# A change to a kernel

A Trainium2 kernel in raw Bass. Each change is traced through the code before it is run; then its result is given, and at the end why.

## The inputs

From the reference program:

~~~python
kernel_name = 'mk_seq_postln_d1_jaxref_r8_c4c50a'
~~~

The reference program's inputs, by name, type and shape:

~~~text
L0_attn_x: float32 [2, 1024, 256]
L0_attn_w_aq: float32 [4, 4, 256, 128]
L0_attn_w_ak: float32 [4, 256, 128]
L0_attn_w_av: float32 [4, 256, 128]
L0_attn_w_ao: float32 [4, 4, 128, 256]
L0_ffn_gate_w: float32 [256, 64]
L0_ffn_bias: float32 [64]
L0_ffn_w_gate: float32 [64, 256, 96]
L0_ffn_w_up: float32 [64, 256, 96]
L0_ffn_w_down: float32 [64, 96, 256]
L0_ffn_ws_gate: float32 [256, 96]
L0_ffn_ws_up: float32 [256, 96]
L0_ffn_ws_down: float32 [96, 256]
~~~

## The kernel

This version passes the check below. Parts that the changes do not touch are left out, as marked.

~~~python
from contextlib import ExitStack
import numpy as np
import concourse.bass as bass
from concourse import mybir
ALU = mybir.AluOpType
ACT = mybir.ActivationFunctionType
AX_X = mybir.AxisListType.X
F32 = mybir.dt.float32
F32R = mybir.dt.float32r
BF16 = mybir.dt.bfloat16
U32 = mybir.dt.uint32
P = 128
B, T, M = 2, 1024, 256
G, H, D = 4, 4, 128
NT = T // P
TILES = B * NT
MC = M // P
HD = H * D
NEG = -1e30
EPS = 1e-5
E, K, F = 64, 6, 96
EG, KG = 8, 4
# ... lines 23 to 42 stand in the diff
POOL_TILES = range(4, NT)
BLOCKS = ["K", "V", 0, 1, 2, 3]
# ... lines 45 to 81 left out
def schedule():
# ... lines 83 to 98 left out
    def scale(n):
        if scaled_first(n // H):
            seq.append(("scale", n))
# ... lines 102 to 106 left out
        for step, ahead, heads in BETWEEN:
# ... lines 108 to 114 left out
    for n in range(HEADS):
# ... lines 116 to 131 left out
        before = n - late
# ... lines 133 to 140 left out
        if (g, h) == (1, 2):
            drain(i * G)
# ... lines 143 to 165 left out
PT_AT = {s[1:]: n for n, s in enumerate(s for s in SEQ if s[0] == "ptrans")}
PT_ALL = len(PT_AT)
# ... lines 168 to 171 left out
QKT_AT = {s[1:]: n for n, s in enumerate(s for s in SEQ if s[0] == "qkt")}
assert [s[1:] for s in SEQ if s[0] == "qkt"] == list(ROPE_AT)
# ... lines 174 to 181 stand in the diff
        def sb(name, shape, dt, where=ctx):
            return where.enter_context(nc.sbuf_tensor(name, shape, dt))
        def sem(name):
            return ctx.enter_context(nc.semaphore(name))
        ident = sb("ident", [P, P], F32)
        ident_bf = sb("ident_bf", [P, P], BF16)
        causal_bf = sb("causal_bf", [P, P], BF16)
        before_bf = sb("before_bf", [P, P], BF16)
# ... lines 190 to 199 stand in the diff
        taken = sb("taken", [P, E], BF16)
        wr_hi = sb("wr_hi", [P, MC, 256], F32R)
        wr_lo = sb("wr_lo", [P, MC, 256], F32R)
        wsd_hi = sb("wsd_hi", [F, M], F32R)
        wsd_lo = sb("wsd_lo", [F, M], F32R)
# ... lines 205 to 218 stand in the diff
        xt_hi = sb("xt_hi", [P, MC, P], F32R, att)
        xt_lo = sb("xt_lo", [P, MC, P], F32R, att)
        q_cos = sb("q_cos", [P, H, 2, D // 2], F32, att)
        q_sin = sb("q_sin", [P, H, 2, D // 2], F32, att)
        q_rot = sb("q_rot", [P, H, 2, D // 2], F32, att)
        neg_max = sb("neg_max", [P, 8], F32, att)
# ... lines 225 to 231 stand in the diff
        mean_var = sb("mean_var", [P, 2], F32, att)
        var_eps = sb("var_eps", [P, 1], F32, att)
# ... lines 234 to 240 left out
        z_sb = sb("z_sb", [P, M], F32, att)
# ... lines 242 to 260 left out
        pos6 = sb("pos6", [P, K], F32, att)
        over = sb("over", [P, K], F32, att)
# ... lines 263 to 295 stand in the diff
        const_ready = sem("const_ready")
        ident_ready = sem("ident_ready")
        pool_own = sem("pool_own")
# ... lines 299 to 304 left out
        whi_ready = [sem(f"whi_ready{n}") for n in range(6)]
        wlo_ready = [sem(f"wlo_ready{n}") for n in range(6)]
# ... lines 307 to 316 stand in the diff
        x_loaded = [sem(f"x_loaded{n}") for n in range(XB)]
# ... lines 318 to 324 left out
        scores_ready = sem("scores_ready")
        max_ready = sem("max_ready")
        probs_ready = sem("probs_ready")
        ptrans_ready = sem("ptrans_ready")
        pv_done = sem("pv_done")
# ... lines 330 to 344 left out
        z_stored = sem("z_stored")
        chose_ready = sem("chose_ready")
        count_ready = sem("count_ready")
        placed = sem("placed")
# ... lines 349 to 374 stand in the diff
            start = 512 * (n // 2 % 2) if few else 0
            return slice(start, start + blocks(n // H) * P)
# ... lines 377 to 384 stand in the diff
        w_lo_f = w_lo[:, :, :, :, :].rearrange("p n h c d -> p n (h c d)")
        raw_r = ot[:, 0, :].rearrange("p (c n) -> p c n", c=MC)
# ... lines 387 to 391 left out
        def reader(ins, step):
            ins.then_inc(ring_read[PLACE[step][0]], 1)
        def bank(step):
            return ring[:, PLACE[step][0], :]
# ... lines 396 to 403 stand in the diff
                sp.dma_start(x_sb[:, i % XB, :], xf[i * P:(i + 1) * P, :]).then_inc(x_loaded[i % XB], 16)
            load_x(0)
            for name in BLOCKS_IN_TURN:
# ... lines 407 to 409 left out
                sp.dma_start(w_raw[:, n, :].rearrange("p (h y) -> p h y", h=H),
                             src.rearrange("h (p c) d -> p h (c d)", c=MC)).then_inc(w_loaded[n], 16)
# ... lines 412 to 416 left out
            sp.dma_start(raw_r[:, :, 0:E], gate_w.rearrange("(p c) e -> p c e", c=MC)).then_inc(wr_loaded, 16)
            sp.dma_start(raw_r[:, :, E:E + F], ws_gate.rearrange("(p c) e -> p c e", c=MC)).then_inc(wr_loaded, 16)
            sp.dma_start(raw_r[:, :, E + F:], ws_up.rearrange("(p c) e -> p c e", c=MC)).then_inc(wr_loaded, 16)
            sp.dma_start(raw_d, ws_down).then_inc(wsd_loaded, 16)
# ... lines 421 to 423 left out
            sp.dma_start(wo[:, :, :], w_ao.rearrange("g h d m -> d (g h) m")).then_inc(wo_loaded, 16)
            sp.wait_ge(const_ready, 1)
# ... lines 426 to 442 stand in the diff
                    if i >= XB:
                        sp.wait_ge(var_ready, i - XB + 1)
# ... lines 445 to 492 stand in the diff
            def link(ins):
                own[0] += 1
                ins.then_inc(pool_own, 1)
                pool.wait_ge(pool_own, own[0])
            link(pool.memset(ident[:, :], 0.0))
            link(pool.affine_select(out=ident[:, :], in_=ident[:, :], compare_op=ALU.not_equal, fill=1.0, base=0,
# ... lines 499 to 504 stand in the diff
            link(pool.affine_select(out=causal_bf[:, :], in_=causal_bf[:, :], compare_op=ALU.is_ge, fill=NEG, base=0,
                                    pattern=[[-1, P]], channel_multiplier=1))
            link(pool.memset(before_bf[:, :], 0.0))
            link(pool.affine_select(out=before_bf[:, :], in_=before_bf[:, :], compare_op=ALU.is_ge, fill=1.0, base=0,
                                    pattern=[[-1, P]], channel_multiplier=1))
            link(pool.memset(ones_bf[:, :], 1.0))
            link(pool.memset(minus_half[:, :], -0.5))
            link(pool.memset(taken[:, :], 0.0))
# ... lines 513 to 525 stand in the diff
                    read(pool, s)
# ... lines 527 to 537 left out
                if s[0] == "outproj":
                    pool.wait_ge(var_ready, s[1] + 1)
                    pool.tensor_tensor(rstd[:, :], var_eps[:, :], minus_half[:, :], ALU.pow).then_inc(rstd_ready, 1)
                if s[0] == "place":
# ... lines 542 to 545 left out
                    for k in range(K):
                        pool.indirect_dma_start(
# ... lines 548 to 581 stand in the diff
                return act.activation(hi, raw, ACT.Copy)
            for s in SEQ:
# ... lines 584 to 599 left out
                if kind == "proj" and s[2] == "V":
                    act.wait_ge(proj_ready, PROJ_AT[s[1:]] + 1)
                    if s[1] == NT:
                        act.wait_ge(pv_done, PT_ALL // B)
# ... lines 604 to 624 left out
                if kind == "exp":
# ... lines 626 to 631 left out
                    else:
                        act.wait_ge(ptrans_ready, PT_AT[(u - 2, blocks(u - 2) - 1)] + 1)
                        if not scaled_first(u - 2):
                            act.wait_ge(inv_ready, INV_AT[u - 2] + 1)
                    act.activation(probs[:, u % 2, h, 0:blocks(u) * P], s_ps[:, n % 2, score_cols(n)], ACT.Exp,
                                   bias=neg_max[:, n % 8:n % 8 + 1],
                                   accum_out=row_sum[:, u % 2, h:h + 1]).then_inc(probs_ready, 1)
                if kind == "ptrans":
                    n = PT_AT[s[1:]]
                    act.wait_ge(ptrans_ready, n + 1)
                    if n >= PTB:
                        act.wait_ge(pv_done, n - PTB + 1)
# ... lines 644 to 656 left out
                if kind == "rtr":
# ... lines 658 to 660 left out
                    act.activation(sig[:, :], bank(s)[:, 0:E + F], ACT.Exp, scale=-1.0).then_inc(exp_ready, 1)
                if kind == "ht":
                    act.wait_ge(ht_ready, s[1] + 1)
                    if s[1] >= 1:
# ... lines 665 to 720 stand in the diff
                r, turn = PLACE[step]
# ... lines 722 to 724 left out
            for s in SEQ:
# ... lines 726 to 730 left out
                if kind == "xt":
                    i = s[1]
                    pe.wait_ge(x_loaded[i % XB], 16 * (i // XB + 1))
                    xc = x_sb[:, i % XB, :].rearrange("t (p c) -> t c p", c=MC)
                    for c in range(MC):
                        ins = pe.transpose(bank(s)[:, c * P:(c + 1) * P], xc[:, c, :], ident[:, :])
                    ins.then_inc(xt_ready, 1)
                if kind == "proj":
# ... lines 739 to 742 left out
                    for c in range(MC):
                        for xp, wp in PASSES:
                            ins = pe.matmul(bank(s), (xt_hi, xt_lo)[xp][:, c, :], (w_hi, w_lo)[wp][:, n, :, c, :],
                                            start=(c == 0 and xp == wp == 0), stop=(c == MC - 1 and xp == 1))
                    ins.then_inc(proj_ready, 1)
# ... lines 748 to 802 left out
                if kind == "outproj":
# ... lines 804 to 809 left out
                    ins.then_inc(attn_ready, 1)
                if kind == "x1t":
                    i = s[1]
                    pe.wait_ge(x1_ready, i + 1)
                    xc = row[:, i % 2, 0:M].rearrange("t (p c) -> t c p", c=MC)
                    for c in range(MC):
                        ins = pe.transpose(bank(s)[:, c * P:(c + 1) * P], xc[:, c, :], ident[:, :])
                    ins.then_inc(x1t_ready, 1)
                if kind == "rtr":
                    read(pe, ("x1t", s[1]))
                    pe.wait_ge(wmisc_lo_ready, 2)
                    for c in range(MC):
                        for xp, wp in PASSES:
                            ins = pe.matmul(bank(s)[:, 0:E + 2 * F], (x1t_hi, x1t_lo)[xp][:, c, :],
                                            (wr_hi, wr_lo)[wp][:, c, :],
                                            start=(c == 0 and xp == wp == 0), stop=(c == MC - 1 and xp == 1))
                    ins.then_inc(rtr_ready, 1)
                if kind == "ht":
                    read(pe, ("rtr", s[1]))
                    pe.transpose(bank(s)[0:F, 0:P], hid[:, :], ident[:, :]).then_inc(ht_ready, 1)
# ... lines 830 to 834 left out
                if kind == "sd":
                    read(pe, ("ht", s[1]))
                    for n, (hp, wp) in enumerate(PASSES):
                        ins = pe.matmul(bank(s)[:, 0:M], (ht_hi, ht_lo)[hp][:, :], (wsd_hi, wsd_lo)[wp][:, :],
# ... lines 839 to 894 stand in the diff
                return dve.tensor_tensor(lo, raw, hi.bitcast(F32), ALU.subtract)
            links = [0]
            def later(ins):
                links[0] += 1
                ins.then_inc(dve_own, 1)
            def settled():
                dve.wait_ge(dve_own, links[0])
# ... lines 902 to 909 stand in the diff
            for s in SEQ:
# ... lines 911 to 1047 left out
                if kind == "pick" and part == 7:
                    after(dve.tensor_tensor(onehot_s[:, :, :], onehot[:, :, :], wide(sig[:, 0:E], K), ALU.mult))
                    dve.tensor_reduce(top_s[:, :], onehot_s[:, :, :], AX_X, ALU.add).then_inc(picked, 1)
# ... lines 1051 to 1061 left out
                if kind == "sd":
                    i = s[1]
                    dve.wait_ge(sd_ready, i + 1)
                    if i >= 1:
                        dve.wait_ge(z_stored, 16 * i)
                    reader(dve.tensor_tensor(z_sb[:, :], bank(s)[:, 0:M], row[:, i % 2, 0:M], ALU.add), s)
                if kind == "place":
# ... lines 1069 to 1075 left out
                    after(dve.scalar_tensor_tensor(row[:, i % 2, S_AT:S_AT + K], top_atf[:, 0:K], float(HALF),
                                                             pos6[:, :], ALU.mult, ALU.add))
# ... lines 1078 to 1157 stand in the diff
    half = D // 2
    freqs = np.power(10000.0, -np.arange(half) / half).astype(np.float32)
    angles = (np.arange(T, dtype=np.float32)[:, None] * freqs[None, :]).astype(np.float64)
    scale = float(D) ** -0.25
# ... lines 1162 to 1176 left out
~~~

## The check

Each version is built for the chip and then run in the instruction-level simulator with its race detector on. The run must end, and the outputs must be finite and agree with the reference within bounds. A version can fail by a data race, a semaphore race, a deadlock, NaN or inf, wrong values, a read of memory that it has not written, or a refusal by the build. The simulator fills memory that was never written with NaN and refuses most reads of bytes that still belong to an earlier tile.

## Change 1, to the kernel above

~~~diff
--- before.py
+++ after.py
@@ -23,20 +23,23 @@
 SCALE = 2.5
 CAP = 2 * (256 * K // E)
 PAIRS = E // 2
-WB = 8
-ROUNDS = PAIRS // WB
+HOMES = 28
+SLOT_CHUNKS = 4
+PER_CHUNK = PAIRS // SLOT_CHUNKS
 EB = 4
-FB = 4
+TURNS = 2
+TABLES = 2 * TURNS
 HALF = P // 2
 TOKENS = B * T
+TABLE = TOKENS + P
+FINAL = 4
+PER_ROW = TOKENS // P // FINAL
 W_AT, S_AT, T_AT, ROW = M, M + K, M + 2 * K, M + 16
 FAR = 1.0e5
 UNITS = TILES * G
 HEADS = UNITS * H
 PTB = 3
 LAG = 2
-SUM_LINKS = 4
-EXPERT_LINKS = 6
 RING = 3
 XB = 3
 SCALED_FROM = 6
@@ -174,8 +177,7 @@
 def build(nc, x, w_aq, w_ak, w_av, w_ao, gate_w, bias, w_gate, w_up, w_down, ws_gate, ws_up, ws_down,
           rope_cos, rope_sin, out):
     slot_rows = nc.dram_tensor("slot_rows", (E * HALF, ROW), F32, kind="Internal").ap()
-    expert_rows = nc.dram_tensor("expert_rows", (TOKENS * K, M), F32, kind="Internal").ap()
-    z_rows = nc.dram_tensor("z_rows", (TOKENS, M), F32, kind="Internal").ap()
+    sums = nc.dram_tensor("sums", (TABLES * TABLE, M), F32, kind="Internal").ap()
     xf = x.rearrange("b t m -> (b t) m")
     of = out.rearrange("b t m -> (b t) m")
     with ExitStack() as ctx:
@@ -190,10 +192,11 @@
         ones_bf = sb("ones_bf", [P, P], BF16)
         minus_half = sb("minus_half", [P, 1], F32)
         iota_e = sb("iota_e", [P, E], F32)
-        choice_far = sb("choice_far", [P, K], F32)
+        slot_at = sb("slot_at", [P, PAIRS], F32)
+        row_base = sb("row_base", [P, PAIRS], F32)
+        spare = sb("spare", [P, 1], F32)
         pool_cell = sb("pool_cell", [P, 1], F32)
         dve_cell = sb("dve_cell", [P, 1], F32)
-        held = sb("held", [1, FB], F32)
         bias_sb = sb("bias_sb", [P, E], F32)
         blank = sb("blank", [P, ROW], F32)
         token = sb("token", [P, 1], F32)
@@ -205,14 +208,15 @@
         att = ExitStack()
         w_hi = sb("w_hi", [P, 6, H, MC, D], F32R, att)
         w_lo = sb("w_lo", [P, 6, H, MC, D], F32R, att)
-        wo = sb("wo", [P, G * H, M], F32, att)
         kt_hi = sb("kt_hi", [P, G, T], F32R, att)
         kt_lo = sb("kt_lo", [P, G, T], F32R, att)
-        v_sb = sb("v_sb", [P, NT, G * D], F32, att)
+        qt_hi = sb("qt_hi", [P, 2, HD], F32R, att)
+        qt_lo = sb("qt_lo", [P, 2, HD], F32R, att)
         probs = sb("probs", [P, 2, H, T], F32, att)
         pt = sb("pt", [P, PTB, HD], F32, att)
-        qt_hi = sb("qt_hi", [P, 2, HD], F32R, att)
-        qt_lo = sb("qt_lo", [P, 2, HD], F32R, att)
+        v_sb = sb("v_sb", [P, NT, G * D], F32, att)
+        wo = sb("wo", [P, G * H, M], F32, att)
+        ot = sb("ot", [P, G, HD], F32, att)
         cos_sb = sb("cos_sb", [P, NT, D // 2], F32, att)
         sin_sb = sb("sin_sb", [P, NT, D // 2], F32, att)
         x_sb = sb("x_sb", [P, XB, M], F32, att)
@@ -225,7 +229,6 @@
         row_sum = sb("row_sum", [P, 2, H], F32, att)
         inv_sum = sb("inv_sum", [P, 2, H], F32, att)
         inv_row = sb("inv_row", [P, HD], F32, att)
-        ot = sb("ot", [P, G, HD], F32, att)
         row = sb("row", [P, 2, ROW], F32, att)
         y_sb = sb("y_sb", [P, M], F32, att)
         stats = sb("stats", [P, 6], F32, att)
@@ -263,33 +266,28 @@
         slot_u = sb("slot_u", [P, 2, K], U32, att)
         att.close()
         exp = ExitStack()
-        wgu = sb("wgu", [P, WB, 2, 2, MC, F], F32, exp)
-        wdn = sb("wdn", [F, WB, 2, M], F32, exp)
-        srow = sb("srow", [P, WB, ROW], F32, exp)
+        wexp = sb("wexp", [P, HOMES, 2 * 2 * MC * F + 2 * M], F32, exp)
+        srow = sb("srow", [P, PAIRS, ROW], F32, exp)
         sxt = sb("sxt", [P, 2, MC, P], F32, exp)
-        gexp = sb("gexp", [P, F], F32, exp)
-        gsig = sb("gsig", [P, F], F32, exp)
-        gact = sb("gact", [P, F], F32, exp)
+        gsig = sb("gsig", [P, 2, F], F32, exp)
+        gact = sb("gact", [P, 2, F], F32, exp)
+        hid_e = sb("hid_e", [P, 2, F], F32, exp)
         hid_t = sb("hid_t", [F, 2, P], F32, exp)
-        hid_e = sb("hid_e", [P, 2, F], F32, exp)
-        slot_now = sb("slot_now", [P, 1], F32, exp)
-        mine = sb("mine", [P, K], F32, exp)
-        mine_k = sb("mine_k", [P, K], F32, exp)
-        slot_w = sb("slot_w", [P, WB], F32, exp)
-        which = sb("which", [P, 1], F32, exp)
-        goal = sb("goal", [P, 1], F32, exp)
-        goal_u = sb("goal_u", [P, EB], U32, exp)
-        nmr = sb("nmr", [P, FB, 1], F32, exp)
+        mine = sb("mine", [P, PER_CHUNK, K], F32, exp)
+        slot_w = sb("slot_w", [P, PAIRS], F32, exp)
+        goal = sb("goal", [P, PER_CHUNK], F32, exp)
+        goal_u = sb("goal_u", [P, PAIRS], U32, exp)
         erow = sb("erow", [P, EB, M], F32, exp)
-        yk = sb("yk", [P, FB, K, M], F32, exp)
-        zf = sb("zf", [P, FB, M], F32, exp)
-        ysum = sb("ysum", [P, FB, M], F32, exp)
-        fstats = sb("fstats", [P, 6], F32, exp)
-        fmv = sb("fmv", [P, FB, 2], F32, exp)
-        fve = sb("fve", [P, FB, 1], F32, exp)
-        frs = sb("frs", [P, FB, 1], F32, exp)
-        fout = sb("fout", [P, FB, M], F32, exp)
         exp.close()
+        fin = ExitStack()
+        fsum = sb("fsum", [P, FINAL, TABLES, PER_ROW * M], F32, fin)
+        fstats = sb("fstats", [P, PER_ROW, 6], F32, fin)
+        fmv = sb("fmv", [P, FINAL, PER_ROW, 2], F32, fin)
+        fve = sb("fve", [P, FINAL, PER_ROW], F32, fin)
+        frs = sb("frs", [P, FINAL, PER_ROW], F32, fin)
+        nmr = sb("nmr", [P, FINAL, PER_ROW], F32, fin)
+        fout = sb("fout", [P, FINAL, PER_ROW * M], F32, fin)
+        fin.close()
         s_ps = ctx.enter_context(nc.psum_tensor("s_ps", [P, 2, T], F32))
         o_ps = ctx.enter_context(nc.psum_tensor("o_ps", [P, 512], F32))
         ring = ctx.enter_context(nc.psum_tensor("ring", [P, RING, 512], F32))
@@ -307,10 +305,8 @@
         wmisc_hi_ready = sem("wmisc_hi_ready")
         wmisc_lo_ready = sem("wmisc_lo_ready")
         picked = sem("picked")
-        slot_now_ready = sem("slot_now_ready")
         hid_e_ready = sem("hid_e_ready")
         htr_ready = sem("htr_ready")
-        dve_own2 = sem("dve_own2")
         blank_stored = sem("blank_stored")
         experts_blank = sem("experts_blank")
         attention_left = sem("attention_left")
@@ -349,26 +345,26 @@
         scattered = [sem(f"scattered{n}") for n in range(2)]
         stood = sem("stood")
         dve_own = sem("dve_own")
-        experts_loaded = [sem(f"experts_loaded{n}") for n in range(WB)]
-        srow_loaded = [sem(f"srow_loaded{n}") for n in range(WB)]
+        experts_loaded = [sem(f"experts_loaded{n}") for n in range(HOMES)]
+        srow_loaded = [sem(f"srow_loaded{n}") for n in range(SLOT_CHUNKS)]
         st_ready = sem("st_ready")
         sxt_ready = sem("sxt_ready")
         gu_ready = sem("gu_ready")
-        gexp_ready = sem("gexp_ready")
+        gsig_ready = sem("gsig_ready")
         hid_t_ready = sem("hid_t_ready")
         dn_ready = sem("dn_ready")
-        goal_ready = sem("goal_ready")
+        slots_known = sem("slots_known")
         erow_ready = sem("erow_ready")
-        erow_sent = [sem(f"erow_sent{n}") for n in range(EB)]
-        yk_loaded = [sem(f"yk_loaded{n}") for n in range(FB)]
-        zf_loaded = [sem(f"zf_loaded{n}") for n in range(FB)]
+        erow_sent = [sem(f"erow_sent{n}") for n in range(TURNS)]
+        fsum_loaded = [sem(f"fsum_loaded{n}") for n in range(FINAL)]
+        half_ready = sem("half_ready")
         fvar_ready = sem("fvar_ready")
         frs_ready = sem("frs_ready")
         nmr_ready = sem("nmr_ready")
-        half_ready = sem("half_ready")
         fout_ready = sem("fout_ready")
+        exp_own = sem("exp_own")
         fin_own = sem("fin_own")
-        out_stored = [sem(f"out_stored{n}") for n in range(FB)]
+        out_stored = sem("out_stored")
         block = ctx.enter_context(nc.Block())
         def score_cols(n):
             few = blocks(n // H) <= 4
@@ -377,8 +373,13 @@
         def scores_used(n):
             few = blocks(n // H) <= 4 and (n < 2 or blocks((n - 2) // H) <= 4)
             return n - 3 if few else n - 1
-        def at(b, per, n):
-            return b * per + n
+        GATE_UP = 2 * 2 * MC * F
+        def gate_up_weights(n, e, c):
+            return wexp[:, n % HOMES, 0:GATE_UP].rearrange("p (e a c f) -> p e a c f", e=2, a=2, c=MC)[:, e, :, c, :]
+        def down_weights(n, e):
+            return wexp[0:F, n % HOMES, GATE_UP + e * M:GATE_UP + (e + 1) * M]
+        def bytes_of(*tiles):
+            return sum(int(np.prod(z.shape[1:])) * 4 for z in tiles)
         w_raw = probs[:, :, :, :].rearrange("p s h t -> p (s h t)")[:, 0:6 * H * MC * D].rearrange(
             "p (n x) -> p n x", n=6)
         w_hi_f = w_hi[:, :, :, :, :].rearrange("p n h c d -> p n (h c d)")
@@ -396,8 +397,20 @@
         def wide(ap, n):
             return ap.rearrange("p (a x) -> p a x", a=1).to_broadcast([P, n, ap.shape[1]])
         def used(eng, semaphore, n):
-            if not (isinstance(n, int) and n <= 0):
+            if n > 0:
                 eng.wait_ge(semaphore, n)
+        def x_bank(n):
+            return s_ps[:, 0, n % 2 * 512:n % 2 * 512 + MC * P]
+        def gate_bank(n):
+            return s_ps[:, 1, n % 2 * 512:n % 2 * 512 + 2 * F]
+        def hidden_bank(n):
+            return (o_ps[0:F, 0:P], ring[0:F, 2, 0:P])[n % 2]
+        def down_bank(n):
+            return ring[:, n % 2, 0:M]
+        table_rows = sums.rearrange("(a r) m -> r a m", a=TABLES)
+        token_rows = [sums[a * TABLE:a * TABLE + TOKENS, :].rearrange("(p c r) m -> p c (r m)", p=P, c=FINAL)
+                      for a in range(TABLES)]
+        out_rows = of.rearrange("(p c r) m -> p c (r m)", p=P, c=FINAL)
         @block.sync
         def _(sp):
             def load_x(i):
@@ -426,17 +439,25 @@
             sp.dma_start(slot_rows.rearrange("(p n) r -> p n r", p=P),
                          blank[:, :].rearrange("p (a r) -> p a r", a=1).to_broadcast([P, E * HALF // P, ROW])
                          ).then_inc(blank_stored, 16)
-            def load_pair(n, k):
+            def load_pair(n):
+                k = n % HOMES
                 for a, w in enumerate((w_gate, w_up)):
-                    sp.dma_start(wgu[:, k, :, a, :, :].rearrange("p e c f -> p e (c f)"),
-                                 w[bass.ds(2 * n, 2), :, :].rearrange("e (p c) f -> p e (c f)", c=MC)
+                    dst = wexp[:, k, 0:GATE_UP].rearrange("p (e a y) -> p e a y", e=2, a=2)[:, :, a, :]
+                    sp.dma_start(dst, w[2 * n:2 * n + 2, :, :].rearrange("e (p c) f -> p e (c f)", c=MC)
                                  ).then_inc(experts_loaded[k], 16)
-                sp.dma_start(wdn[:, k, :, :], w_down[bass.ds(2 * n, 2), :, :].rearrange("e f m -> f e m")
+                sp.dma_start(wexp[0:F, k, GATE_UP:].rearrange("f (e m) -> f e m", e=2),
+                             w_down[2 * n:2 * n + 2, :, :].rearrange("e f m -> f e m")
                              ).then_inc(experts_loaded[k], 16)
-            def blank_experts(i):
-                sp.dma_start(expert_rows[i * P * K:(i + 1) * P * K, :].rearrange("(p n) m -> p n m", p=P),
-                             blank[:, 0:M].rearrange("p (a r) -> p a r", a=1).to_broadcast([P, K, M])
+            def homes_in(*tiles):
+                return min(bytes_of(*tiles) // bytes_of_home, HOMES)
+            def blank_sums(i):
+                sp.dma_start(table_rows[i * P:(i + 1) * P, 1:, :],
+                             blank[:, 0:M].rearrange("p (a r) -> p a r", a=1).to_broadcast([P, TABLES - 1, M])
                              ).then_inc(experts_blank, 16)
+            bytes_of_home = (GATE_UP + 2 * M) * 4
+            sp.dma_start(table_rows[TOKENS:, :, :],
+                         blank[:, 0:M].rearrange("p (a r) -> p a r", a=1).to_broadcast([P, TABLES, M])
+                         ).then_inc(experts_blank, 16)
             for s in SEQ:
                 if s[0] == "xt" and 1 <= s[1] < TILES - 1:
                     i = s[1] + 1
@@ -445,48 +466,37 @@
                     load_x(i)
                 if s[0] == "proj" and s[2] == 3:
                     sp.wait_ge(proj_ready, PROJ_AT[s[1:]] + 1)
-                    blank_experts(s[1])
+                    blank_sums(s[1])
                 if s == ("proj", TILES - 1, 3):
                     sp.wait_ge(proj_ready, len(PROJ_AT))
-                    for k in range(WB):
-                        load_pair(k, k)
+                    for n in range(homes_in(w_hi, w_lo)):
+                        load_pair(n)
+                if s == ("outproj", TILES - 1):
+                    for n in range(homes_in(w_hi, w_lo), HOMES):
+                        if n == homes_in(w_hi, w_lo):
+                            sp.wait_ge(scores_ready, HEADS)
+                        if n == homes_in(w_hi, w_lo, kt_hi, kt_lo, qt_hi, qt_lo):
+                            sp.wait_ge(ptrans_ready, PT_ALL)
+                        if n == homes_in(w_hi, w_lo, kt_hi, kt_lo, qt_hi, qt_lo, probs):
+                            sp.wait_ge(pv_done, PT_ALL)
+                        load_pair(n)
                 if s[0] == "sd":
                     i = s[1]
                     read(sp, s)
-                    sp.dma_start(z_rows[i * P:(i + 1) * P, :], z_sb[:, :]).then_inc(z_stored, 16)
+                    sp.dma_start(sums[i * P:(i + 1) * P, :], z_sb[:, :]).then_inc(z_stored, 16)
             sp.wait_ge(z_stored, 16 * TILES)
-            def load_slots(n, k):
-                sp.dma_start(srow[:, k, :], slot_rows[bass.ds(n * P, P), :]).then_inc(srow_loaded[k], 16)
-            sp.wait_ge(attention_left, 1)
-            for n in range(2):
-                sp.wait_ge(scattered[n], 8 * K * TILES)
-            for k in range(WB):
-                load_slots(k, k)
-            with sp.Fori(1, PAIRS // WB) as r:
-                for k in range(WB):
-                    sp.wait_ge(dn_ready, at(r, WB, k + 1 - WB))
-                    load_slots(r * WB + k, k)
-                    load_pair(r * WB + k, k)
-            for n in range(EB):
-                sp.wait_ge(erow_sent[n], 16 * (PAIRS // EB))
-            def sums(t, k):
-                used(sp, fvar_ready, t - FB + 1)
-                sp.dma_start(yk[:, k, :, :], expert_rows[bass.ds(t * P * K, P * K), :].rearrange(
-                    "(p k) m -> p k m", k=K)).then_inc(yk_loaded[k], 16)
-                sp.dma_start(zf[:, k, :], z_rows[bass.ds(t * P, P), :]).then_inc(zf_loaded[k], 16)
-            def store(t, k):
-                sp.wait_ge(fout_ready, t + 1)
-                sp.dma_start(of[bass.ds(t * P, P), :], fout[:, k, :]).then_inc(out_stored[k], 16)
-            for k in range(FB):
-                sums(k, k)
-            with sp.Fori(1, TILES // FB) as r:
-                for k in range(FB):
-                    sums(r * FB + k, k)
-                    store(r * FB + k - FB, k)
-            for k in range(FB):
-                store(TILES - FB + k, k)
-            for k in range(FB):
-                sp.wait_ge(out_stored[k], 16 * (TILES // FB))
+            for n in range(HOMES, PAIRS):
+                sp.wait_ge(dn_ready, n - HOMES + 1)
+                load_pair(n)
+            for n in range(TURNS):
+                sp.wait_ge(erow_sent[n], 16 * (PAIRS // TURNS))
+            for c in range(FINAL):
+                for a in range(TABLES):
+                    sp.dma_start(fsum[:, c, a, :], token_rows[a][:, c, :]).then_inc(fsum_loaded[c], 16)
+            for c in range(FINAL):
+                sp.wait_ge(fout_ready, PER_ROW * (c + 1))
+                sp.dma_start(out_rows[:, c, :], fout[:, c, :]).then_inc(out_stored, 16)
+            sp.wait_ge(out_stored, 16 * FINAL)
         @block.gpsimd
         def _(pool):
             own = [0]
@@ -499,6 +509,7 @@
                                     pattern=[[-1, P]], channel_multiplier=1))
             pool.memset(pool_cell[:, :], 0.0).then_inc(ident_ready, 1)
             link(pool.memset(blank[:, :], 0.0))
+            link(pool.memset(blank[:, T_AT:T_AT + 1], FAR))
             pool.memset(blank[:, S_AT:S_AT + K], -1.0).then_inc(const_ready, 1)
             link(pool.tensor_copy(ident_bf[:, :], ident[:, :]))
             link(pool.memset(causal_bf[:, :], 0.0))
@@ -513,13 +524,15 @@
             link(pool.memset(row[:, :, :], 0.0))
             link(pool.iota(iota_e[:, :], pattern=[[1, E]], base=0, channel_multiplier=0,
                            allow_small_or_imprecise_dtypes=True))
-            link(pool.iota(choice_far[:, :], pattern=[[1, K]], base=-int(FAR), channel_multiplier=0,
+            link(pool.iota(slot_at[:, :], pattern=[[P, PAIRS]], base=0, channel_multiplier=1,
+                           allow_small_or_imprecise_dtypes=True))
+            for e in range(2):
+                link(pool.iota(row_base[e * HALF:(e + 1) * HALF, :], pattern=[[0, PAIRS // TURNS], [2 * TABLE, TURNS]],
+                               base=e * TABLE, channel_multiplier=0, allow_small_or_imprecise_dtypes=True))
+            link(pool.iota(spare[:, :], pattern=[[0, 1]], base=TOKENS, channel_multiplier=1,
                            allow_small_or_imprecise_dtypes=True))
             pool.iota(token[:, :], pattern=[[0, 1]], base=-P, channel_multiplier=1,
                       allow_small_or_imprecise_dtypes=True).then_inc(const_ready, 1)
-            def stand(n):
-                used(pool, stood, n)
-                pool.tensor_tensor(pool_cell[:, 0:1], minus_half[:, :], minus_half[:, :], ALU.mult).then_inc(stood, 1)
             for s in SEQ:
                 if s[0] == "proj" and s[2] != "V":
                     n = ROPE_AT[s[1:]]
@@ -548,34 +561,28 @@
                             slot_rows[:, :], bass.IndirectOffsetOnAxis(ap=slot_u[:, i % 2, k:k + 1], axis=0),
                             row[:, i % 2, :], None, bounds_check=E * HALF - 1, oob_is_err=False
                         ).then_inc(scattered[i % 2], 16)
-            def send(n, k):
-                pool.wait_ge(goal_ready, n + 1)
+            pool.wait_ge(experts_blank, 16 * (TILES + 1))
+            pool.wait_ge(z_stored, 16 * TILES)
+            for n in range(PAIRS):
+                if n % PER_CHUNK == 0:
+                    pool.wait_ge(slots_known, n // PER_CHUNK + 1)
                 pool.wait_ge(erow_ready, n + 1)
-                stand(n)
+                used(pool, erow_sent[n % TURNS], 16 * (n // TURNS))
                 pool.indirect_dma_start(
-                    expert_rows[:, :], bass.IndirectOffsetOnAxis(ap=goal_u[:, k % EB:k % EB + 1], axis=0),
-                    erow[:, k % EB, :], None, bounds_check=TOKENS * K - 1, oob_is_err=False
-                ).then_inc(erow_sent[k % EB], 16)
-            pool.wait_ge(attention_left, 1)
-            pool.iota(slot_now[:, :], pattern=[[0, 1]], base=-P, channel_multiplier=1,
-                      allow_small_or_imprecise_dtypes=True).then_inc(slot_now_ready, 1)
-            pool.wait_ge(experts_blank, 16 * TILES)
-            with pool.Fori(0, PAIRS // WB) as r:
-                for k in range(WB):
-                    send(r * WB + k, k)
-            def half(r, k):
-                pool.wait_ge(yk_loaded[k], at(r, 16, 16))
-                pool.tensor_tensor(yk[:, k, 0:3, :], yk[:, k, 0:3, :], yk[:, k, 3:6, :], ALU.add
+                    sums[:, :], bass.IndirectOffsetOnAxis(ap=goal_u[:, n:n + 1], axis=0),
+                    erow[:, n % EB, :], None, bounds_check=TABLES * TABLE - 1, oob_is_err=True, compute_op=ALU.add
+                ).then_inc(erow_sent[n % TURNS], 16)
+            def deviation(c):
+                pool.wait_ge(fvar_ready, c + 1)
+                pool.tensor_tensor(frs[:, c, :], fve[:, c, :], minus_half[:, :].to_broadcast([P, PER_ROW]), ALU.pow
+                                   ).then_inc(frs_ready, 1)
+            for c in range(FINAL):
+                pool.wait_ge(fsum_loaded[c], 16 * TABLES)
+                pool.tensor_tensor(fsum[:, c, 2, :], fsum[:, c, 2, :], fsum[:, c, 3, :], ALU.add
                                    ).then_inc(half_ready, 1)
-            def deviation(r, k):
-                pool.wait_ge(fvar_ready, at(r, FB, k + 1))
-                pool.tensor_tensor(frs[:, k, :], fve[:, k, :], minus_half[:, :], ALU.pow).then_inc(frs_ready, 1)
-            with pool.Fori(0, TILES // FB) as r:
-                for k in range(FB):
-                    half(r, k)
-                    if k:
-                        deviation(r, k - 1)
-                deviation(r, FB - 1)
+                if c:
+                    deviation(c - 1)
+            deviation(FINAL - 1)
         @block.scalar
         def _(act):
             def split(hi, raw):
@@ -665,56 +672,44 @@
                         act.wait_ge(sd_ready, s[1])
                     split(ht_hi[:, :], bank(s)[0:F, 0:P]).then_inc(ht_hi_ready, 1)
             act.wait_ge(attention_left, 1)
-            def slots_in(n, k):
+            act.wait_ge(z_stored, 16 * TILES)
+            for n in range(2):
+                act.wait_ge(scattered[n], 8 * K * TILES)
+            for g in range(SLOT_CHUNKS):
+                act.dma_start(srow[:, g * PER_CHUNK:(g + 1) * PER_CHUNK, :],
+                              slot_rows[g * PER_CHUNK * P:(g + 1) * PER_CHUNK * P, :].rearrange(
+                                  "(n p) r -> p n r", p=P)).then_inc(srow_loaded[g], 16)
+            def slots_in(n):
                 act.wait_ge(st_ready, n + 1)
                 used(act, gu_ready, n - 1)
-                act.activation(sxt[:, k % 2, :, :], s_ps[:, k % 2, 0:MC * P].rearrange("p (c s) -> p c s", c=MC),
+                act.activation(sxt[:, n % 2, :, :], x_bank(n).rearrange("p (c s) -> p c s", c=MC),
                                ACT.Copy).then_inc(sxt_ready, 1)
-            def gate_exp(n, k):
+            def gate_sig(n):
                 act.wait_ge(gu_ready, n + 1)
-                used(act, hid_e_ready, n)
-                act.activation(gexp[:, :], s_ps[:, k % 2, 512:512 + F], ACT.Exp, scale=-1.0
-                               ).then_inc(gexp_ready, 1)
-            def hidden_in(r, k):
-                n, k = at(r, WB, k), k % WB
-                act.wait_ge(htr_ready, n + 1)
-                used(act, dn_ready, n - 1)
-                act.activation(hid_t[:, k % 2, :], ring[0:F, 2, 0:P], ACT.Copy).then_inc(hid_t_ready, 1)
-            def rows_out(r, k):
-                n, r, k = at(r, WB, k), r + k // WB, k % WB
+                used(act, hid_e_ready, n - 1)
+                act.activation(gsig[:, n % 2, :], gate_bank(n)[:, 0:F], ACT.Sigmoid).then_inc(gsig_ready, 1)
+            def rows_out(n):
                 act.wait_ge(dn_ready, n + 1)
-                used(act, erow_sent[k % EB], at(r, 16 * WB // EB, 16 * (k // EB)))
-                act.activation(erow[:, k % EB, :], ring[:, k % 2, 0:M], ACT.Copy, scale=slot_w[:, k:k + 1]
+                if n % PER_CHUNK == 0:
+                    act.wait_ge(slots_known, n // PER_CHUNK + 1)
+                used(act, erow_sent[n % TURNS], 16 * ((n - EB) // TURNS + 1))
+                act.activation(erow[:, n % EB, :], down_bank(n), ACT.Copy, scale=slot_w[:, n:n + 1]
                                ).then_inc(erow_ready, 1)
-            def expert_round(r, last=False):
-                for k in range(WB):
-                    n = at(r, WB, k)
-                    if not (last and k == WB - 1):
-                        slots_in(n + 1, k + 1)
-                    gate_exp(n, k)
-                    if k >= 2 or not isinstance(r, int) or r > 0:
-                        rows_out(r, k - 2)
-                    if k >= 1 or not isinstance(r, int) or r > 0:
-                        hidden_in(r, k - 1)
-            slots_in(0, 0)
-            expert_round(0)
-            with act.Fori(1, ROUNDS - 1) as r:
-                expert_round(r)
-            expert_round(ROUNDS - 1, last=True)
-            rows_out(ROUNDS - 1, WB - 2)
-            hidden_in(ROUNDS - 1, WB - 1)
-            rows_out(ROUNDS - 1, WB - 1)
-            def scale(r, k):
-                n = at(r, FB, k)
-                act.wait_ge(nmr_ready, n + 1)
-                used(act, out_stored[k], at(r, 16, 0))
-                act.activation(fout[:, k, :], ysum[:, k, :], ACT.Identity, bias=nmr[:, k, :], scale=frs[:, k, :]
-                               ).then_inc(fout_ready, 1)
-            for k in range(FB):
-                scale(0, k)
-            with act.Fori(1, TILES // FB) as r:
-                for k in range(FB):
-                    scale(r, k)
+            for n in range(PAIRS + 2):
+                if n == 0:
+                    slots_in(0)
+                if n + 1 < PAIRS:
+                    slots_in(n + 1)
+                if n < PAIRS:
+                    gate_sig(n)
+                if n >= 2:
+                    rows_out(n - 2)
+            for c in range(FINAL):
+                act.wait_ge(nmr_ready, c + 1)
+                for r in range(PER_ROW):
+                    cols = slice(r * M, (r + 1) * M)
+                    act.activation(fout[:, c, cols], fsum[:, c, 0, cols], ACT.Identity, bias=nmr[:, c, r:r + 1],
+                                   scale=frs[:, c, r:r + 1]).then_inc(fout_ready, 1)
         @block.tensor
         def _(pe):
             def begin(step):
@@ -839,56 +834,47 @@
                                         start=(n == 0), stop=(n == 2))
                     ins.then_inc(sd_ready, 1)
             pe.wait_ge(attention_left, 1)
-            def slots_t(r, k):
-                n, r, k = at(r, WB, k), r + k // WB, k % WB
-                pe.wait_ge(srow_loaded[k], at(r, 16, 16))
+            def slots_t(n):
+                if n % PER_CHUNK == 0:
+                    pe.wait_ge(srow_loaded[n // PER_CHUNK], 16)
                 used(pe, sxt_ready, n - 1)
-                xc = srow[:, k, 0:M].rearrange("t (p c) -> t c p", c=MC)
+                xc = srow[:, n, 0:M].rearrange("t (p c) -> t c p", c=MC)
                 for c in range(MC):
-                    ins = pe.transpose(s_ps[:, k % 2, c * P:(c + 1) * P], xc[:, c, :], ident[:, :])
+                    ins = pe.transpose(x_bank(n)[:, c * P:(c + 1) * P], xc[:, c, :], ident[:, :])
                 ins.then_inc(st_ready, 1)
-            def gate_up(r, k):
-                n = at(r, WB, k)
-                pe.wait_ge(experts_loaded[k], at(r, 48, 48))
+            def gate_up(n):
+                pe.wait_ge(experts_loaded[n % HOMES], 48 * (n // HOMES + 1))
                 pe.wait_ge(sxt_ready, n + 1)
                 used(pe, hid_e_ready, n - 1)
                 for e in range(2):
                     half = slice(e * HALF, (e + 1) * HALF)
                     for c in range(MC):
-                        ins = pe.matmul(s_ps[half, k % 2, 512:512 + 2 * F], sxt[:, k % 2, c, half],
-                                        wgu[:, k, e, :, c, :], start=(c == 0), stop=(c == MC - 1))
+                        ins = pe.matmul(gate_bank(n)[half, :], sxt[:, n % 2, c, half], gate_up_weights(n, e, c),
+                                        start=(c == 0), stop=(c == MC - 1))
                 ins.then_inc(gu_ready, 1)
-            def hidden_t(r, k):
-                n, k = at(r, WB, k), k % WB
+            def hidden_t(n):
                 pe.wait_ge(hid_e_ready, n + 1)
-                used(pe, hid_t_ready, n)
-                pe.transpose(ring[0:F, 2, 0:P], hid_e[:, k % 2, :], ident[:, :]).then_inc(htr_ready, 1)
-            def down(r, k):
-                n, k = at(r, WB, k), k % WB
+                used(pe, hid_t_ready, n - 1)
+                pe.transpose(hidden_bank(n), hid_e[:, n % 2, :], ident[:, :]).then_inc(htr_ready, 1)
+            def down(n):
                 pe.wait_ge(hid_t_ready, n + 1)
                 used(pe, erow_ready, n - 1)
                 for e in range(2):
                     half = slice(e * HALF, (e + 1) * HALF)
-                    ins = pe.matmul(ring[half, k % 2, 0:M], hid_t[:, k % 2, half], wdn[:, k, e, :],
+                    ins = pe.matmul(down_bank(n)[half, :], hid_t[:, n % 2, half], down_weights(n, e),
                                     start=True, stop=True)
                 ins.then_inc(dn_ready, 1)
-            def expert_round(r, last=False):
-                for k in range(WB):
-                    if not (last and k == WB - 1):
-                        slots_t(r, k + 1)
-                    gate_up(r, k)
-                    if k >= 2 or not isinstance(r, int) or r > 0:
-                        down(r, k - 2)
-                    if k >= 1 or not isinstance(r, int) or r > 0:
-                        hidden_t(r, k - 1)
-            slots_t(0, 0)
-            expert_round(0)
-            with pe.Fori(1, ROUNDS - 1) as r:
-                expert_round(r)
-            expert_round(ROUNDS - 1, last=True)
-            down(ROUNDS - 1, WB - 2)
-            hidden_t(ROUNDS - 1, WB - 1)
-            down(ROUNDS - 1, WB - 1)
+            for n in range(PAIRS + 2):
+                if n == 0:
+                    slots_t(0)
+                if n + 1 < PAIRS:
+                    slots_t(n + 1)
+                if n < PAIRS:
+                    gate_up(n)
+                if n >= 2:
+                    down(n - 2)
+                if 1 <= n <= PAIRS:
+                    hidden_t(n - 1)
         @block.vector
         def _(dve):
             def low(lo, raw, hi):
@@ -902,8 +888,6 @@
             def after(ins):
                 later(ins)
                 settled()
-            def hold(n):
-                dve.tensor_copy(held[0:1, n:n + 1], minus_half[0:1, :])
             def each(ap, n):
                 return ap.rearrange("p (x a) -> p x a", a=1).to_broadcast([P, ap.shape[1], n])
             dve.wait_ge(const_ready, 2)
@@ -1078,80 +1062,62 @@
                     dve.tensor_copy(slot_u[:, i % 2, :], row[:, i % 2, S_AT:S_AT + K]).then_inc(placed, 1)
             dve.wait_ge(placed, TILES)
             dve.tensor_copy(dve_cell[:, :], pos6[:, 0:1]).then_inc(attention_left, 1)
-            dve.wait_ge(slot_now_ready, 1)
             links[0] = 0
-            def after2(r, ins):
+            def step(ins):
                 links[0] += 1
-                ins.then_inc(dve_own2, 1)
-                return at(r, EXPERT_LINKS * WB, links[0])
-            def need(mark):
-                dve.wait_ge(dve_own2, mark)
-            def expert_round(r):
-                links[0] = 0
-                for k in range(WB):
-                    n = at(r, WB, k)
-                    gate_up = s_ps[:, k % 2, 512:512 + 2 * F]
-                    dve.wait_ge(srow_loaded[k], at(r, 16, 16))
-                    now = after2(r, dve.tensor_scalar(slot_now[:, :], slot_now[:, :], float(P), None, ALU.add))
-                    dve.wait_ge(gexp_ready, n + 1)
-                    plus = after2(r, dve.tensor_scalar(gsig[:, :], gexp[:, :], 1.0, None, ALU.add))
-                    need(now)
-                    used(dve, erow_ready, at(r, WB, k - WB + 1))
-                    dve.scalar_tensor_tensor(mine[:, :], srow[:, k, S_AT:S_AT + K], slot_now[:, 0:1],
-                                             srow[:, k, W_AT:W_AT + K], ALU.is_equal, ALU.mult,
-                                             accum_out=slot_w[:, k:k + 1])
-                    place = after2(r, dve.scalar_tensor_tensor(mine_k[:, :], srow[:, k, S_AT:S_AT + K],
-                                                               slot_now[:, 0:1], choice_far[:, :],
-                                                               ALU.is_equal, ALU.mult, accum_out=which[:, :]))
-                    need(plus)
-                    inverse = after2(r, dve.reciprocal(gact[:, :], gsig[:, :]))
-                    need(place)
-                    goal_at = after2(r, dve.tensor_scalar(goal[:, :], srow[:, k, T_AT:T_AT + 1], float(K),
-                                                          which[:, 0:1], ALU.mult, ALU.add))
-                    need(inverse)
-                    gated = after2(r, dve.tensor_tensor(gsig[:, :], gate_up[:, 0:F], gact[:, :], ALU.mult))
-                    need(goal_at)
-                    used(dve, erow_sent[k % EB], at(r, 16 * WB // EB, 16 * (k // EB)))
-                    dve.tensor_scalar(goal_u[:, k % EB:k % EB + 1], goal[:, :], FAR, None, ALU.add
-                                      ).then_inc(goal_ready, 1)
-                    need(gated)
-                    used(dve, htr_ready, n - 1)
-                    dve.tensor_tensor(hid_e[:, k % 2, :], gate_up[:, F:], gsig[:, :], ALU.mult).then_inc(hid_e_ready, 1)
-                assert links[0] == EXPERT_LINKS * WB, links[0] / WB
-            expert_round(0)
-            with dve.Fori(1, ROUNDS) as r:
-                expert_round(r)
-            def add(r, ins):
+                ins.then_inc(exp_own, 1)
+                dve.wait_ge(exp_own, links[0])
+            def slots_of(g):
+                pairs = slice(g * PER_CHUNK, (g + 1) * PER_CHUNK)
+                dve.wait_ge(srow_loaded[g], 16)
+                step(dve.tensor_tensor(mine[:, :, :], srow[:, pairs, S_AT:S_AT + K], each(slot_at[:, pairs], K),
+                                       ALU.is_equal))
+                step(dve.tensor_tensor(mine[:, :, :], mine[:, :, :], srow[:, pairs, W_AT:W_AT + K], ALU.mult))
+                step(dve.tensor_reduce(slot_w[:, pairs], mine[:, :, :], AX_X, ALU.add))
+                step(dve.tensor_scalar(goal[:, :], srow[:, pairs, T_AT], spare[:, 0:1], None, ALU.min))
+                step(dve.tensor_tensor(goal_u[:, pairs], goal[:, :], row_base[:, pairs], ALU.add))
+                dve.tensor_copy(dve_cell[:, :], spare[:, :]).then_inc(slots_known, 1)
+            def gated(n):
+                dve.wait_ge(gsig_ready, n + 1)
+                used(dve, htr_ready, n - 1)
+                step(dve.tensor_tensor(gact[:, n % 2, :], gate_bank(n)[:, 0:F], gsig[:, n % 2, :], ALU.mult))
+                dve.tensor_tensor(hid_e[:, n % 2, :], gate_bank(n)[:, F:], gact[:, n % 2, :], ALU.mult
+                                  ).then_inc(hid_e_ready, 1)
+            def hidden_in(n):
+                dve.wait_ge(htr_ready, n + 1)
+                used(dve, dn_ready, n - 1)
+                dve.tensor_copy(hid_t[:, n % 2, :], hidden_bank(n)).then_inc(hid_t_ready, 1)
+            for n in range(PAIRS + 1):
+                if n < PAIRS:
+                    gated(n)
+                if n % PER_CHUNK == 0 and n < PAIRS:
+                    slots_of(n // PER_CHUNK)
+                if n >= 1:
+                    hidden_in(n - 1)
+            links[0] = 0
+            def add(ins):
                 links[0] += 1
                 ins.then_inc(fin_own, 1)
-                dve.wait_ge(fin_own, at(r, SUM_LINKS * FB, links[0]))
-            def add_up(r, k):
-                t = at(r, FB, k)
-                dve.wait_ge(half_ready, t + 1)
-                dve.wait_ge(zf_loaded[k], at(r, 16, 16))
-                used(dve, fout_ready, t - FB + 1)
-                dve.tensor_tensor(ysum[:, k, :], yk[:, k, 0, :], zf[:, k, :], ALU.add)
-                add(r, dve.tensor_tensor(yk[:, k, 1, :], yk[:, k, 1, :], yk[:, k, 2, :], ALU.add))
-                add(r, dve.tensor_tensor(ysum[:, k, :], ysum[:, k, :], yk[:, k, 1, :], ALU.add))
-                add(r, dve.bn_stats(fstats[:, :], ysum[:, k, :]))
-                hold(k)
-                add(r, dve.bn_aggr(fmv[:, k, :], fstats[:, :]))
-                dve.tensor_scalar(fve[:, k, :], fmv[:, k, 1:2], EPS, None, ALU.add).then_inc(fvar_ready, 1)
-            def shift(r, k):
-                dve.wait_ge(frs_ready, at(r, FB, k + 1))
-                dve.tensor_scalar(nmr[:, k, :], fmv[:, k, 0:1], -1.0, frs[:, k, 0:1], ALU.mult, ALU.mult
-                                  ).then_inc(nmr_ready, 1)
-            def final_round(r):
-                links[0] = 0
-                for k in range(FB):
-                    add_up(r, k)
-                    if k:
-                        shift(r, k - 1)
-                shift(r, FB - 1)
-                assert links[0] == SUM_LINKS * FB, links
-            final_round(0)
-            with dve.Fori(1, TILES // FB) as r:
-                final_round(r)
+                dve.wait_ge(fin_own, links[0])
+            def shift(c):
+                dve.wait_ge(frs_ready, c + 1)
+                dve.scalar_tensor_tensor(nmr[:, c, :], fmv[:, c, :, 0], -1.0, frs[:, c, :], ALU.mult, ALU.mult
+                                         ).then_inc(nmr_ready, 1)
+            for c in range(FINAL):
+                dve.wait_ge(fsum_loaded[c], 16 * TABLES)
+                add(dve.tensor_tensor(fsum[:, c, 0, :], fsum[:, c, 0, :], fsum[:, c, 1, :], ALU.add))
+                if c:
+                    shift(c - 1)
+                dve.wait_ge(half_ready, c + 1)
+                add(dve.tensor_tensor(fsum[:, c, 0, :], fsum[:, c, 0, :], fsum[:, c, 2, :], ALU.add))
+                for r in range(PER_ROW):
+                    ins = dve.bn_stats(fstats[:, r, :], fsum[:, c, 0, r * M:(r + 1) * M])
+                add(ins)
+                for r in range(PER_ROW):
+                    ins = dve.bn_aggr(fmv[:, c, r, :], fstats[:, r, :])
+                add(ins)
+                dve.tensor_scalar(fve[:, c, :], fmv[:, c, :, 1], EPS, None, ALU.add).then_inc(fvar_ready, 1)
+            shift(FINAL - 1)
 _INS = ["L0_attn_x", "L0_attn_w_aq", "L0_attn_w_ak", "L0_attn_w_av", "L0_attn_w_ao", "L0_ffn_gate_w", "L0_ffn_bias",
         "L0_ffn_w_gate", "L0_ffn_w_up", "L0_ffn_w_down", "L0_ffn_ws_gate", "L0_ffn_ws_up", "L0_ffn_ws_down"]
 def rope_tables():
~~~

### Trace

1. Hunks in order.
- Constants: HOMES=28, SLOT_CHUNKS=4, PER_CHUNK=8, TURNS=2, TABLES=4, TABLE=2176, FINAL=4, PER_ROW=4.
- DRAM: `sums` replaces `expert_rows` and `z_rows`.
- Constant tiles: `slot_at`, `row_base`, `spare` come in; `choice_far` and `held` go.
- Attention pool: qt, v_sb, wo and ot are reordered. Expert pool: `wexp`, whole `srow`, doubled gate tiles. New `fin` pool.
- Semaphores: 28 `experts_loaded`, 4 `srow_loaded`, 2 `erow_sent`, plus `slots_known` and `exp_own`.
- Helpers: PSUM bank maps and table views; `used` takes integers only.
- SP: early home loads, blanking, final loads and stores. Pool: blank token FAR, iotas, accumulating sends. ACT, PE and DVE: unrolled expert loops and a new final phase.

2. Homes over attention bytes. A home is (768+512)*4 = 5120 B. w_hi+w_lo = 49152, giving 9 homes. Adding kt 32768 and qt 8192 gives 90112, or 17 homes. Adding probs 32768 gives 122880, or 24 homes. pt ends at 129024 and v_sb at 145408; 28 homes end at 143360. Does a home reach a buffer before its wait? Home 8 ends at 46080, inside w_lo. Home 9 crosses into kt_hi after `scores_ready, HEADS`. Home 17 (87040..92160) crosses into probs after `ptrans_ready, PT_ALL`. Home 24 begins exactly at pt after `pv_done, PT_ALL`. PE is the last reader of each, and its operands were finished by their producers before it read. The waits close this.

3. Can SP block there for ever? The waits stand at `("outproj", TILES - 1)`. Every pv precedes that outproj, and the z stores that earlier sd steps need come before it in SEQ. SP proceeds.

4. Space. wexp 143360 + srow 32*272*4=34816 gives 178176. sxt adds 2048, three gate tiles 2304, hid_t 1024, the small ones 480, erow 4096: 188128 B. The printed persistent tiles are about 12 KB, so roughly 200 KB against about 212,800 B, with over 5 KiB spare. fin is about 82 KB. Attention is only reordered.

5. srow overwrites wo, ot, x_sb and other attention tiles, the small expert tiles overwrite xt_lo, q_cos and q_sin, and erow reaches into row. ACT waits for `attention_left`, `z_stored` 256 and both `scattered` at 8*6*16=768 before the srow DMAs. DVE's first expert write follows gsig_ready, which follows gu, sxt, st and srow_loaded. The waits removed from SP are therefore present on ACT.

6. PSUM. x banks are s_ps banks 0/1, gate banks 2/3, hidden is o_ps or ring 2, down is ring 0/1: one bank each. Is any bank touched by two engines at once? gate_bank(n) is read by ACT, then by DVE after `gsig_ready, n + 1`; PE rewrites it at n+2 after hid_e_ready n+1. x_bank(n) waits for sxt_ready n-1. hidden_bank(n) waits for hid_t_ready n-1, and down_bank(n) for erow_ready n-1. Each covers pair n-2.

7. SBUF doubles. sxt is guarded by gu_ready n-1 and gsig by hid_e_ready n-1. hid_e and gact are guarded by htr_ready n-1, which implies that the DVE read of gact for n-2 finished. hid_t is guarded by dn_ready n-1.

8. Run for a cycle. PE trip 0: slots 0, 1, gate 0. Trip 1: slots 2, gate 1, hidden_t 0. Trip 2: slots 3, gate 2, down 0, hidden_t 1. DVE: gated 0, slots_of(0), gated 1, hidden_in 0, gated 2, hidden_in 1. ACT reaches gate_sig 2 before rows_out 0. down(2) needs erow_ready 1, which needs dn 1 and slots_known 1; both exist. Middle: DVE n=8 does gated 8, slots_of(1), hidden_in 7, and rows_out(8) comes at ACT trip 10. End: PE trip 32 does down 30 and hidden_t 31; DVE n=32 does hidden_in 31; PE trip 33 does down 31; ACT trip 33 does rows_out 31. No cycle.

9. erow slots. rows_out(4) waits for erow_sent[0]>=16*((4-4)//2+1)=16, send 0. rows_out(31) waits for 16*14=224 on sem 1, which covers sends 1..27. Could a later DMA fill that count? Send n issues only after 16*(n//2), so only one DMA per semaphore is in flight. Closed.

10. Accumulation hazards. The Trainium skill's DMA page warns that duplicates within one accumulating DMA lose addends, and so do overlapping accumulates. Within pair n, row_base gives (n%2)*4352 + e*2176, so each half has its own table; an expert holds a token once. Unused slots carry FAR, and `ALU.min` with spare gives 2048+p, distinct per partition. The largest index is 3*2176+2175=8703, equal to the bound. Same-parity sends are serialized; opposite parities address disjoint tables. The old sends also overlapped in flight over one tensor without a DMA wait.

11. Initial table contents. Table 0 token rows are z stores; tables 1..3 are blanked 16 times, and the spare rows once. The pool waits for 16*17 and z_stored 256. Blank columns 0:M stay zero, since FAR sits at column 268. The blank slot field -1 matches no slot_at, so slot_w is 0 and zeros are added.

12. Slots. slot_at[p,n]=128n+p equals the slot row number, with expert 2n at partitions 0..63. The goal_u sum stays below 2^24, so its fp32 value is exact. iota takes a two-dimensional pattern of 32 values for a [64,32] output; the count agrees, and whether the builder wants equal rank is not shown.

13. Reloads. Pairs 28..31 go to homes 0..3 after dn_ready 1..4; PE waits for 96. gate_up of the same pair preceded its down. Views: y=192 equals c*f, and `[:, e, :, c, :]` gives [128,2,96] for 192 outputs, as in wgu.

14. Final. SP waits for 256 on both erow_sent, so all PE reads of the bytes under fsum are over. fsum_loaded reaches 64 for each chunk. Pool adds 3 into 2 while DVE adds 1 into 0: disjoint. Does half/deviation cycle? Pool: half 0, half 1, deviation 0; DVE's shift(0) comes in trip 1 and half 1 needs only a load. Four bn_stats are followed by a wait on the last; the Vector queue is strict FIFO, and the wait stands before bn_aggr. fout_ready is 4(c+1); out_stored is 64. Token (p c r) views match on input and output.

15. Removed names `stand`, `hold`, `at`: the attention lines that might call them are left out, and nothing printed does.

16. Weighing. No printed line yields a fault. The riskiest access is the accumulating indirect send into `sums`, closed by `used(pool, erow_sent[n % TURNS], 16 * (n // TURNS))` and row_base's disjoint tables. Residual doubt lies in the iota rank and the unseen lines. The forecast is a pass.

Verdict before the run: it passes the check (chance of passing: 80 in 100).

### Result

The version passed the check.

## Why change 1 passed

A near version failed with a data race:

~~~text
RaceCondition: Single-core race (core 0)
READ(blank) without proper synchronization with prior op WRITE(blank) which is Pool instruction #25, but this READ is only synchronized with Pool instructions through #10. The current op is SDMA packets on HWDGE queue of SP (qSPDynamicHW) engines 0,1,2,3,4,5,6,7,8,9,10,11,12,13,14,15 (#16 on engine 0).
Prior Instruction I-338 :  PL Memset wait:S[pool_own]>=17 out=[dt.float32@blank_set+268:[[272, 128], [1, 1]]] mode=Const constant=1203982336  update:S[pool_own]++1
[cut]
~~~

From that version to this one (the hunks that bear on the fault; 3 others are left out):

~~~diff
--- before.py
+++ after.py
@@ -510,4 +510,5 @@
             pool.memset(pool_cell[:, :], 0.0).then_inc(ident_ready, 1)
             link(pool.memset(blank[:, :], 0.0))
+            link(pool.memset(blank[:, T_AT:T_AT + 1], FAR))
             pool.memset(blank[:, S_AT:S_AT + K], -1.0).then_inc(const_ready, 1)
             link(pool.tensor_copy(ident_bf[:, :], ident[:, :]))
@@ -531,5 +532,4 @@
             link(pool.iota(spare[:, :], pattern=[[0, 1]], base=TOKENS, channel_multiplier=1,
                            allow_small_or_imprecise_dtypes=True))
-            link(pool.memset(blank[:, T_AT:T_AT + 1], FAR))
             pool.iota(token[:, :], pattern=[[0, 1]], base=-P, channel_multiplier=1,
                       allow_small_or_imprecise_dtypes=True).then_inc(const_ready, 1)
~~~

The change gives unused slots a token of `FAR`, which SP must copy into `slot_rows`. That copy reads every column of `blank` after `sp.wait_ge(const_ready, 1)` only. Here `link(pool.memset(blank[:, T_AT:T_AT + 1], FAR))` stands before the memset of -1.0 that raises `const_ready`, and `link` makes Pool wait for its completion, so a value of 1 implies the column is written.

The near version had the same memset just before the `token` iota, ahead only of the second increment. Its message names a Memset at `blank_set+268`; T_AT is 256+12=268, and 1203982336 is the bit pattern of 1e5. Its wait `S[pool_own]>=17` equals the 17 links before it. The reader is an SP DMA. It is likely the `slot_rows` store, since the `sums` blanking reads only columns 0:M. The deciding rule comes from the message and the code: where a DMA reads what another engine wrote and no barrier stands between, the read must be ordered after the write by a semaphore that the issuing engine waited on.

The message does not mention `gact` or the `slot_w` reduce, so this run says nothing about those edits. Likely effect on a chip, not run: unused slots keep token 0, and several accumulate onto one row within one DMA. The Trainium skill's DMA page says such duplicates lose addends.

The trace in hindsight. The forecast was right. Steps 10 and 11 decided it: disjoint tables, distinct spare rows and blanking before the sends. The numbers recount: homes 9, 17 and 24; 188128 B; top row 8703; waits 224, 256, 96 and 64. One figure is false: step 4 puts the printed persistent tiles at about 12 KB, but they add up to 9684 B per partition, so the expert phase needs about 197.8 KB and its conclusion that the tiles fit still stands. Step 11 is incomplete: it places `FAR` at column 268 and counts the blanking, but never asks which `const_ready` value covers that new write before the `slot_rows` store, the risk the near version met. Step 3 rests on the left-out SEQ order. The pass settles, for the builder and the simulator, step 12's doubt about the iota rank and step 15's doubt about removed helper names.

To carry over. When a change adds another write to a constant tile that a DMA copies out, check that the write completes before the exact semaphore increment the DMA's queue waits for, not merely before a later increment of the same semaphore.
